# A change to a kernel

A Trainium2 kernel in raw Bass. Each change is traced through the code before it is run; then its result is given, and at the end why.

## The inputs

From the reference program:

~~~python
kernel_name = 'mk_vit_tower_d1_tok_img768_r4_f00210'
~~~

The reference program's inputs, by name, type and shape:

~~~text
x: float32 [16, 3, 64, 64]
L0_tok_W0: float32 [64, 48]
L0_tok_b0: float32 [64]
L0_tok_W1: float32 [64, 192]
L0_tok_b1: float32 [64]
L0_tok_W2: float32 [64, 768]
L0_tok_b2: float32 [64]
L0_tok_Wf: float32 [192, 192]
L0_tok_bf: float32 [192]
L0_tok_idx0: int32 [4096]
L0_tok_idx1: int32 [1024]
L0_tok_idx2: int32 [256]
L0_attn_W_attn: float32 [192, 576]
L0_attn_b_attn: float32 [576]
L0_attn_W_proj: float32 [192, 192]
L0_attn_b_proj: float32 [192]
L0_ffn_weights_in: float32 [21, 192]
L0_ffn_weights_out: float32 [21, 192]
~~~

## The kernel

This version passes the check below. Parts that the changes do not touch are left out, as marked.

~~~python
import concourse.bass as bass
from concourse import mybir
from contextlib import ExitStack
B, CH, IMG = 16, 3, 64
GP, EMB = 16, 64
D = 3 * EMB
S = IMG * IMG // GP
P = 128
TT = S // P
NT = B * TT
H, HS = 12, 16
HALF = D // 2
F0, F1, F2 = CH, 4 * CH, 16 * CH
T1, T2 = S // 4, S // 16
NODES = 21
NCO = 32
EPS = 1e-5
PARTS = 3
KQ = 6 * HS
KM = KQ + 2
G = 3
HG = H // G
SU = 9
SCALE = 0.25
class Image:
    def __init__(self, pair, off):
        self.pair, self.off = pair, off
        number = off if isinstance(pair, int) else None
        self.first, self.second, self.last = number == 0, number == 1, number == B - 1
    def __add__(self, n):
        return Image(self.pair, self.off + n)
    def __sub__(self, n):
        return Image(self.pair, self.off - n)
    def count(self, per, more=0):
        return self.pair * (2 * per) + (self.off * per + more)
def vit_tower_kernel(nc, x0, x1, x2, ix0, ix1, ix2, w0, w1t, w2t, wft, bcol, bf,
# ... lines 37 to 39 left out
    ALU = mybir.AluOpType
    ACT = mybir.ActivationFunctionType
    AX = mybir.AxisListType
    ctx = ExitStack()
    with ctx:
        def sb(name, shape, dt=fp32):
            return ctx.enter_context(nc.sbuf_tensor(name, shape, dt))
        def sem(name):
            return ctx.enter_context(nc.semaphore(name))
        ID = sb("ID", [P, P])
        CARRY = sb("CARRY", [1, 2])
        IDB = sb("IDB", [P, P], bf16)
        MASKQ = sb("MASKQ", [P, 4, P], bf16)
# ... lines 53 to 55 left out
        WFS = sb("WFS", [EMB, 3, D])
        WA = sb("WA", [HALF, 2, 3 * D])
        WP = sb("WP", [HALF, 2, D])
        WIN = sb("WIN", [HALF, 2, NODES])
        WEX = sb("WEX", [NCO, D])
        BC = sb("BC", [EMB, 3])
        BFB = sb("BFB", [P, D])
        BQK = sb("BQK", [HALF, 4])
        BV = sb("BV", [P, D])
        BP = sb("BP", [P, D])
# ... lines 66 to 68 left out
        CB = sb("CB", [P, D])
        C0 = sb("C0", [GP * F0, D])
        HT = sb("HT", [P, NT, D])
        ST = sb("ST", [P, NT, 6])
        MV = sb("MV", [P, NT, 2])
        VE = sb("VE", [P, NT])
        SD = sb("SD", [P, NT])
        RSTD = sb("RSTD", [P, NT])
        NMR = sb("NMR", [P, NT])
        XN = sb("XN", [P, TT, D])
        XNT = sb("XNT", [HALF, 2, S])
        PART = [sb(f"PART{i}", [HALF, 4, S], bf16) for i in range(PARTS)]
        RES = sb("RES", [HALF, 4, S])
        QS = [sb(f"QS{i}", [KM, H, S], bf16) for i in range(2)]
        KS = [sb(f"KS{i}", [KM, H, S], bf16) for i in range(2)]
        VA = [sb(f"VA{i}", [P, TT, H, 32]) for i in range(2)]
        MX = sb("MX", [P, TT, H])
        MP = sb("MP", [P, G, TT, 2, HG], bf16)
        MT = sb("MT", [2 * HG, G, S], bf16)
        OT = sb("OT", [P, 3, S])
        RC = sb("RC", [P, TT, H])
        ON = sb("ON", [P, TT, D])
        ONT = sb("ONT", [HALF, 2, S])
# ... lines 92 to 94 left out
        CO = sb("CO", [P, NT, NCO])
        with ExitStack() as early:
            tok = lambda name, shape, dt=fp32: early.enter_context(nc.sbuf_tensor(name, shape, dt))
# ... lines 98 to 107 left out
            LH = tok("LH", [P, NT, P])
            RH = tok("RH", [P, B, D])
        PT = sb("PT", [P, SU, 512])
        X2 = sb("X2", [P, 4, D])
        X2T = [sb(f"X2T{i}", [HALF, 2, P]) for i in range(4)]
        LG = sb("LG", [P, NT, NODES])
        GE = sb("GE", [P, NT, NODES])
        SG = sb("SG", [P, NT, NODES])
        NS = sb("NS", [P, NT, NODES])
        RE = sb("RE", [P, NT, 22])
        QQ = sb("QQ", [P, NT, 10])
        COT = [sb(f"COT{i}", [NCO, P]) for i in range(4)]
        OUTS = sb("OUTS", [P, 4, 2 * D])
        BANK = [ctx.enter_context(nc.psum_tensor(f"bank{i}", [P, 512], fp32)) for i in range(8)]
# ... lines 122 to 129 left out
        xn_ok, xt_ps, xnt_ok, qk_ps, p0_ok, r_ok, p1_ok, p2_ok = [
            sem(n) for n in ("xn_ok", "xt_ps", "xnt_ok", "qk_ps", "p0_ok", "r_ok", "p1_ok", "p2_ok")]
        stored, stacked = [sem(f"stored_{w}") for w in "qk"], sem("stacked")
        v_ps, v_ok = sem("v_ps"), sem("v_ok")
        s_ps, max_ok, mh_ok, mp_ok, mt_ps, mt_ok = [
            sem(n) for n in ("s_ps", "max_ok", "mh_ok", "mp_ok", "mt_ps", "mt_ok")]
        st_ps, exp_ok, av_ps, ot_ok, m_in, cut_ok, carried = [sem(n) for n in ("st_ps", "exp_ok", "av_ps", "ot_ok", "m_in", "cut_ok", "carried")]
        t1_ps, rc_ok, on_ok, t2_ps, ont_ok, pj_ps, h2_ok = [
            sem(n) for n in ("t1_ps", "rc_ok", "on_ok", "t2_ps", "ont_ok", "pj_ps", "h2_ok")]
# ... lines 139 to 144 left out
        N_CONST = 16
        S_BANK = [0, 1]
        T_BANK = [2, 3]
        O_BANK = [4, 5]
        MA, MB = 6, 7
# ... lines 150 to 152 left out
        def _(sp):
# ... lines 154 to 167 left out
            sp.dma_start(WP[:, :, :], wp.rearrange("(k p) n -> p k n", k=2)).then_inc(ld_const, 16)
            sp.dma_start(WIN[:, :, :], wint.rearrange("(k p) n -> p k n", k=2)).then_inc(ld_const, 16)
            sp.dma_start(WEX[:, :], wext).then_inc(ld_const, 16)
            sp.dma_start(IDB[:, :], identb).then_inc(ld_const, 16)
            sp.dma_start(MASKQ[:, :, :], maskq.rearrange("q (a k) -> q a k", a=1).broadcast_to([P, 4, P])).then_inc(ld_const, 16)
            sp.wait_ge(act_a, 18)
            for b in range(B):
                r = (b % 8) * T2
                sp.dma_start(RH[GP * F0:GP * F0 + T2, b, :], Z2[r:r + T2, b // 8, :]).then_inc(ld_z2, 16)
            def restack(b, par):
                def fixed(value):
                    return value if isinstance(value, int) else sp.snap(value)
                image, half, whole = fixed(b.count(1)), fixed(b.count(2, 1)), fixed(b.count(2, 2))
                in_dram = fixed(b.count(16 * PARTS, 16 * PARTS))
                view = parts[bass.ds(image, 1), :, :, :, :].rearrange("a n (w m) p s -> (a n) w (m p s)", w=2)
                def store(w, n):
                    sp.wait_ge((p0_ok, p1_ok, p2_ok)[n], half if w == 0 else whole)
                    sp.dma_start(parts[bass.ds(image, 1), n, 2 * w:2 * w + 2, :, :].rearrange("a m p s -> p (a m) s"),
                                 PART[n][:, 2 * w:2 * w + 2, :]).then_inc(stored[w], 16)
                def load(w, dst):
                    sp.wait_ge(stored[w], in_dram)
                    row = 0
                    for n in (3, 2, 1):
                        src = view[0:n, w, :] if w else view[3 - n:4 - n, w, :].broadcast_to([n, H * HS * S])
                        sp.dma_start(dst[row:row + n * HS, :, :].rearrange("r h s -> r (h s)"),
                                     src.rearrange("n (d c) -> n d c", d=HS)).then_inc(stacked, 16)
                        row += n * HS
                store(0, 0)
                store(0, 1)
                store(0, 2)
                store(1, 0)
                load(0, QS[par])
                store(1, 1)
                store(1, 2)
                load(1, KS[par])
            for par in range(2):
                restack(Image(0, par), par)
            with sp.Fori(0, (B - 2) // 2) as i:
                for par in range(2):
                    restack(Image(i, 2 + par), par)
            for k in range(NT // 4):
                sp.wait_ge(o_ok, 2 * k + 2)
                sp.dma_start(out[4 * k * P:(4 * k + 4) * P, :].rearrange("(t p) d -> p t d", p=P),
                             OUTS[:, 2 * (k % 2):2 * (k % 2) + 2, :].rearrange("p a (t d) -> p (a t) d", d=D)).then_inc(out_ok[k % 2], 16)
            for n in range(2):
                sp.wait_ge(out_ok[n], 16 * (NT // 8))
        @block.gpsimd
        def _(pool):
# ... lines 216 to 227 left out
            for i in range(2):
# ... lines 229 to 231 left out
                pool.wait_ge(va_init, 4 + 2 * i)
            pool.memset(CARRY[:, :], 0.0).then_inc(va_init, 1)
            pool.memset(CO[:, :, 0:1], 0.0).then_inc(va_init, 1)
            pool.wait_ge(va_init, 8)
            def low(b, w):
                pool.wait_ge(p1_ok, b.count(2, w + 1))
                pool.tensor_tensor(PART[2][:, 2 * w:2 * w + 2, :], RES[:, 2 * w:2 * w + 2, :], PART[1][:, 2 * w:2 * w + 2, :],
                                   ALU.subtract).then_inc(p2_ok, 1)
            def causal(b, g):
                for r in range(3):
                    if r != 1:
                        n = 2 * g + (r == 2)
                        if not (b.first and n == 0):
                            pool.wait_ge(carried, b.count(6, n))
                        pool.wait_ge(exp_ok, b.count(SU, 3 * g + (2 if r == 0 else 3)))
                        pool.tensor_tensor(CARRY[:, 1:2], CARRY[:, 0:1], CARRY[:, 0:1], ALU.add).then_inc(carried, 1)
                    n = 2 if r < 2 else 4
                    e = PT[:, 3 * g + r, :].rearrange("p (h q) -> p h q", h=n)[:, :, 0:P]
                    pool.affine_select(out=e, in_=e, compare_op=ALU.is_ge, fill=0.0, base=0,
                                       pattern=[[0, n], [1, P]], channel_multiplier=-1).then_inc(cut_ok, 1)
            def step(b, has_front, has_back):
                if has_front:
                    low(b + 1, 0)
                if has_back:
                    causal(b - 1, 2)
                if has_front:
                    low(b + 1, 1)
                causal(b, 0)
                causal(b, 1)
            low(Image(0, 0), 0)
            low(Image(0, 0), 1)
            step(Image(0, 0), True, False)
# ... lines 264 to 266 left out
                step(Image(i, 1), True, True)
            step(Image(0, B - 2), True, True)
            step(Image(0, B - 1), False, True)
            causal(Image(0, B - 1), 2)
        @block.scalar
        def _(act):
            act.wait_ge(ld_const, 16 * N_CONST)
            job = 0
            def a_bank():
                return BANK[job % 4]
# ... lines 277 to 301 left out
            def front(b):
                act.wait_ge(xt_ps, b.count(1, 1))
                nc.scalar.copy(XNT[:, :, :], BANK[MB][0:HALF, :].rearrange("p (k s) -> p k s", k=2)).then_inc(xnt_ok, 1)
            def first_part(b, w):
                act.wait_ge(qk_ps, b.count(2, w + 1))
                if not b.first:
                    act.wait_ge(stored[w], b.count(16 * PARTS))
                for m in range(2):
                    ins = nc.scalar.activation(PART[0][:, 2 * w + m, :], BANK[MB][0:HALF, m * S:(m + 1) * S],
                                               ACT.Identity, bias=BQK[:, 2 * w + m:2 * w + m + 1])
                ins.then_inc(p0_ok, 1)
            def middle(b, w):
                act.wait_ge(r_ok, b.count(2, w + 1))
                nc.scalar.copy(PART[1][:, 2 * w:2 * w + 2, :], RES[:, 2 * w:2 * w + 2, :]).then_inc(p1_ok, 1)
            def outputs_t(b):
                act.wait_ge(t2_ps, b.count(1, 1))
                nc.scalar.copy(ONT[:, :, :], BANK[MA][0:HALF, :].rearrange("p (k s) -> p k s", k=2)).then_inc(ont_ok, 1)
            def out_group(b, late):
                if not b.first and not late:
                    act.wait_ge(t1_ps, b.count(2))
                if late:
                    act.wait_ge(av_ps, b.count(3, 3))
                    nc.scalar.copy(OT[:, 2, :], BANK[O_BANK[1]][:, 0:S]).then_inc(ot_ok, 1)
                else:
                    act.wait_ge(av_ps, b.count(3, 2))
                    nc.scalar.copy(OT[:, 0:2, :], BANK[O_BANK[0]][:, :].rearrange("p (g s) -> p g s", g=2)).then_inc(ot_ok, 1)
            def exps(b, par, g):
                for v in range(3 * g, 3 * g + 3):
                    act.wait_ge(st_ps, b.count(SU, v + 1))
                    if not b.first and v % 3 == 0:
                        act.wait_ge(av_ps, (b - 1).count(3, g + 1))
                    nc.scalar.activation(PT[:, v, :], BANK[T_BANK[(SU * par + v) % 2]][:, :], ACT.Exp, scale=SCALE).then_inc(exp_ok, 1)
            def maxima(b, par, g):
                act.wait_ge(mt_ps, b.count(G, g + 1))
                bank = MA if g == 0 else MB
                nc.scalar.copy(MT[:, g, :], BANK[bank][0:2 * HG, 0:S // 2].bitcast(bf16)).then_inc(mt_ok, 1)
                act.wait_ge(mt_ok, b.count(G, g + 1))
                for part in range(2):
                    act.dma_start(QS[par][KQ + part:KQ + part + 1, HG * g:HG * (g + 1), :],
                                  MT[HG * part:HG * (part + 1), g, :]).then_inc(m_in, 16)
            def step(b, par, has_ahead, has_front, has_back):
                if has_front:
                    first_part(b + 1, 0)
                if has_back:
                    out_group(b - 1, False)
                if has_front:
                    middle(b + 1, 0)
                if has_back:
                    exps(b - 1, 1 - par, 2)
                if has_front:
                    first_part(b + 1, 1)
                maxima(b, par, 0)
                if has_front:
                    middle(b + 1, 1)
                if has_back:
                    out_group(b - 1, True)
                exps(b, par, 0)
                maxima(b, par, 1)
                if has_back:
                    outputs_t(b - 1)
                exps(b, par, 1)
                maxima(b, par, 2)
                if has_ahead:
                    front(b + 2)
            front(Image(0, 0))
            for w in range(2):
                first_part(Image(0, 0), w)
                middle(Image(0, 0), w)
            front(Image(0, 1))
            step(Image(0, 0), 0, True, True, False)
            step(Image(0, 1), 1, True, True, True)
            with act.Fori(1, B // 2 - 1) as i:
                step(Image(i, 0), 0, True, True, True)
                step(Image(i, 1), 1, True, True, True)
            step(Image(0, B - 2), 0, False, True, True)
            step(Image(0, B - 1), 1, False, False, True)
            last = Image(0, B - 1)
            out_group(last, False)
            exps(last, 1, 2)
            out_group(last, True)
            outputs_t(last)
            act.wait_ge(var_ok, 2)
            nc.scalar.activation(SD[:, :], VE[:, :], ACT.Sqrt).then_inc(sd_ok, 1)
            for k in range(NT):
                act.wait_ge(x2t_ps, k + 1)
                if k >= 4:
                    act.wait_ge(lg_ps, k - 3)
# ... lines 389 to 397 left out
        def _(dve):
# ... lines 399 to 447 left out
            def norm(b):
                if not b.first:
                    dve.wait_ge(xt_ps, b.count(1))
                for t in range(TT):
                    k = b.count(TT, t)
                    ins = nc.vector.tensor_scalar(XN[:, t, :], HT[:, bass.ds(k, 1), :].rearrange("p a d -> p (a d)"),
                                                  RSTD[:, bass.ds(k, 1)], NMR[:, bass.ds(k, 1)], ALU.mult, ALU.add)
                ins.then_inc(xn_ok, 1)
            def row_max(b, par, u):
                dve.wait_ge(s_ps, b.count(SU, u + 1))
                if u % 3 == 0 and not b.first:
                    dve.wait_ge(mp_ok, (b - 1).count(G, u // 3 + 1))
                bank = BANK[S_BANK[(SU * par + u) % 2]]
                g, r = u // 3, u % 3
                if r == 0:
                    nc.vector.reduce_max(MX[:, 0, HG * g:HG * (g + 1)], bank[:, :].rearrange("p (h k) -> p h k", h=4), AX.X).then_inc(max_ok, 1)
                else:
                    nc.vector.reduce_max(MX[:, 1, HG * g + 2 * r - 2:HG * g + 2 * r], bank[:, :].rearrange("p (h k) -> p h k", h=2), AX.X).then_inc(max_ok, 1)
            def rest(b, w):
                dve.wait_ge(p0_ok, b.count(2, w + 1))
                if not b.first:
                    dve.wait_ge(p2_ok, (b - 1).count(2, w + 1))
                for m in range(2):
                    ins = nc.vector.scalar_tensor_tensor(RES[:, 2 * w + m, :], BANK[MB][0:HALF, m * S:(m + 1) * S],
                                                         BQK[:, 2 * w + m:2 * w + m + 1], PART[0][:, 2 * w + m, :], ALU.add, ALU.subtract)
                ins.then_inc(r_ok, 1)
            def values(b, par):
                dve.wait_ge(v_ps, b.count(1, 1))
                if not (b.first or b.second):
                    dve.wait_ge(av_ps, (b - 1).count(3))
                for t in range(TT):
                    ins = nc.vector.tensor_tensor(VA[par][:, t, :, 0:HS], BANK[MB][:, t * D:(t + 1) * D].rearrange("p (h d) -> p h d", h=H),
                                                  BV[:, :].rearrange("p (h d) -> p h d", h=H), ALU.add)
                ins.then_inc(v_ok, 1)
            def normalise(b, t):
                dve.wait_ge(t1_ps, b.count(2, t + 1))
                o = BANK[T1_BANK[t]][:, 0:3 * P].rearrange("p (h c) -> p h c", h=H)
                nc.vector.reciprocal(RC[:, t, :], o[:, :, HS]).then_inc(rc_ok, 1)
                dve.wait_ge(rc_ok, b.count(2, t + 1))
                nc.vector.tensor_tensor(ON[:, t, :].rearrange("p (h c) -> p h c", h=H), o[:, :, 0:HS],
                                        RC[:, t, :].rearrange("p (h a) -> p h a", a=1).broadcast_to([P, H, HS]), ALU.mult).then_inc(on_ok, 1)
            def minus_max(b, g):
                dve.wait_ge(max_ok, b.count(SU, 3 * g + 3))
                if not b.first:
                    dve.wait_ge(mt_ps, (b - 1).count(G, g + 1))
                mx = MX[:, :, HG * g:HG * (g + 1)]
                nc.vector.tensor_scalar(MP[:, g, :, 0, :], mx, -1.0, None, ALU.mult).then_inc(mh_ok, 1)
                dve.wait_ge(mh_ok, b.count(G, g + 1))
                nc.vector.scalar_tensor_tensor(MP[:, g, :, 1, :], mx, -1.0, MP[:, g, :, 0, :], ALU.mult, ALU.subtract).then_inc(mp_ok, 1)
            def residual(b):
                dve.wait_ge(pj_ps, b.count(1, 1))
                hv = HT[:, bass.ds(b.count(TT), TT), :]
                nc.vector.tensor_tensor(H2[:, :, :], BANK[MA][:, 0:2 * D].rearrange("p (t d) -> p t d", t=2), hv, ALU.add).then_inc(h2_ok, 1)
                dve.wait_ge(h2_ok, b.count(2, 1))
                nc.vector.tensor_tensor(H2[:, :, :], H2[:, :, :], BP[:, :].rearrange("p (a d) -> p a d", a=1).broadcast_to([P, 2, D]),
                                        ALU.add).then_inc(h2_ok, 1)
                dve.wait_ge(h2_ok, b.count(2, 2))
                for t in range(TT):
                    nc.vector.bn_stats(ST2[:, t, :], H2[:, t, :]).then_inc(st2_ok, 1)
                dve.wait_ge(st2_ok, b.count(2, 2))
                nc.vector.tensor_scalar(hv, H2[:, :, :], 1.0, None, ALU.mult)
                for t in range(TT):
                    nc.vector.bn_aggr(MV2[:, t, :], ST2[:, t, :]).then_inc(mv2_ok, 1)
                dve.wait_ge(mv2_ok, b.count(2, 2))
                nc.vector.tensor_scalar(MV[:, bass.ds(b.count(TT), TT), :], MV2[:, :, :], 1.0, None, ALU.mult).then_inc(mvh_ok, 1)
            def step(b, par, has_ahead, has_front, has_back):
                row_max(b, par, 0)
                row_max(b, par, 1)
                if has_front:
                    rest(b + 1, 0)
                row_max(b, par, 2)
                minus_max(b, 0)
                if has_front:
                    rest(b + 1, 1)
                row_max(b, par, 3)
                row_max(b, par, 4)
                row_max(b, par, 5)
                minus_max(b, 1)
                if has_back:
                    normalise(b - 1, 0)
                    normalise(b - 1, 1)
                row_max(b, par, 6)
                row_max(b, par, 7)
                if has_front:
                    values(b + 1, 1 - par)
                row_max(b, par, 8)
                minus_max(b, 2)
                if has_ahead:
                    norm(b + 2)
                if has_back:
                    residual(b - 1)
            dve.wait_ge(nmr_ok, 1)
            norm(Image(0, 0))
            rest(Image(0, 0), 0)
            rest(Image(0, 0), 1)
            values(Image(0, 0), 0)
            norm(Image(0, 1))
            step(Image(0, 0), 0, True, True, False)
            step(Image(0, 1), 1, True, True, True)
            with dve.Fori(1, B // 2 - 1) as i:
                step(Image(i, 0), 0, True, True, True)
                step(Image(i, 1), 1, True, True, True)
            step(Image(0, B - 2), 0, False, True, True)
            step(Image(0, B - 1), 1, False, False, True)
            normalise(Image(0, B - 1), 0)
            normalise(Image(0, B - 1), 1)
            residual(Image(0, B - 1))
            dve.wait_ge(mvh_ok, B)
            rstd(2)
            dve.wait_ge(nmr_ok, 2)
            for k in range(NT):
                if k >= 4:
                    dve.wait_ge(x2t_ps, k - 3)
                nc.vector.tensor_scalar(X2[:, k % 4, :], HT[:, k, :], RSTD[:, k:k + 1], NMR[:, k:k + 1], ALU.mult, ALU.add).then_inc(x2_ok, 1)
                if k % 8 == 7 and k > 8:
                    g = k // 8 - 1
# ... lines 564 to 599 left out
        def _(pe):
# ... lines 601 to 680 left out
            def xn_t(b):
                pe.wait_ge(xn_ok, b.count(1, 1))
                if b.second:
                    pe.wait_ge(v_ok, 1)
                elif not b.first:
                    pe.wait_ge(mt_ok, (b - 2).count(G, G))
                for k in range(2):
                    for t in range(TT):
                        ins = nc.tensor.transpose(BANK[MB][0:HALF, k * S + t * P:k * S + (t + 1) * P], XN[:, t, k * HALF:(k + 1) * HALF], ID[:, :])
                ins.then_inc(xt_ps, 1)
            def qk(b, w):
                pe.wait_ge(xnt_ok, b.count(1, 1))
                if w == 1:
                    pe.wait_ge(r_ok, b.count(2, 1))
                for m in range(2):
                    for k in range(2):
                        ins = nc.tensor.matmul(BANK[MB][0:HALF, m * S:(m + 1) * S], WA[:, k, (2 * w + m) * HALF:(2 * w + m + 1) * HALF],
                                               XNT[:, k, :], start=k == 0, stop=k == 1)
                ins.then_inc(qk_ps, 1)
            def v_proj(b):
                if b.first:
                    pe.wait_ge(r_ok, 2)
                else:
                    pe.wait_ge(mt_ok, (b - 1).count(G, 2))
                for t in range(TT):
                    for k in range(2):
                        ins = nc.tensor.matmul(BANK[MB][:, t * D:(t + 1) * D], XNT[:, k, t * P:(t + 1) * P], WA[:, k, 2 * D:3 * D],
                                               start=k == 0, stop=k == 1)
                ins.then_inc(v_ps, 1)
            def scores(b, par, u):
# ... lines 711 to 718 left out
                if r == 0:
                    for j in range(HG):
                        h = HG * g + j
                        nc.tensor.matmul(bank[:, j * P:(j + 1) * P], QS[par][0:KQ, h, 0:P], KS[par][0:KQ, h, 0:P], start=j == 0, stop=False)
                    nc.tensor.matmul(bank[:, :], IDB[:, :], MASKQ[:, :, :].rearrange("p a k -> p (a k)"), start=False, stop=True).then_inc(s_ps, 1)
                else:
                    for j in range(2):
                        h = HG * g + 2 * (r - 1) + j
                        nc.tensor.matmul(bank[:, j * S:(j + 1) * S], QS[par][0:KQ, h, P:S], KS[par][0:KQ, h, :], start=j == 0, stop=False)
                    nc.tensor.matmul(bank[:, :].rearrange("p (h k) -> p h k", h=2)[:, :, P:S], IDB[:, :], MASKQ[:, 0:2, :],
                                     start=False, stop=True).then_inc(s_ps, 1)
            def max_t(b, g):
                pe.wait_ge(mp_ok, b.count(G, g + 1))
                bank = MA if g == 0 else MB
                if g == 0 and not (b.first or b.second):
                    pe.wait_ge(h2_ok, (b - 1).count(2))
                if g == 1 and not b.last:
                    pe.wait_ge(r_ok, b.count(2, 4))
                if g == 2 and not b.last:
                    pe.wait_ge(v_ok, b.count(1, 2))
                if g > 0 and b.last:
                    pe.wait_ge(mt_ok, b.count(G, 0 if g == 1 else 2))
                for t in range(TT):
                    ins = nc.tensor.transpose(BANK[bank][0:2 * HG, t * P // 2:(t + 1) * P // 2].bitcast(bf16),
                                              MP[:, g, t, :, :].rearrange("p a h -> p (a h)"), IDB[:, :])
                ins.then_inc(mt_ps, 1)
            def scores_t(b, par, v):
                if b.first:
                    if v >= 2:
                        pe.wait_ge(exp_ok, v - 1)
                else:
                    pe.wait_ge(exp_ok, b.count(SU, v - 1))
                bank = BANK[T_BANK[(SU * par + v) % 2]]
                g, r = v // 3, v % 3
                if r == 0:
                    pe.wait_ge(m_in, b.count(G * 32, 32 * (g + 1)))
                if r < 2:
                    for j in range(2):
                        h = HG * g + 2 * r + j
# ... lines 758 to 763 left out
            def weighted(b, par, g):
                pe.wait_ge(cut_ok, b.count(SU, 3 * g + 3))
                if g == 0 and not b.first:
                    pe.wait_ge(ot_ok, (b - 1).count(2, 1))
                if g == 2 and not b.first:
                    pe.wait_ge(on_ok, b.count(2))
                if g == 0:
                    pe.wait_ge(v_ok, b.count(1, 1))
                bank = BANK[O_BANK[g // 2]]
                c = (g % 2) * S
                for j in range(4):
                    nc.tensor.matmul(bank[32 * j:32 * j + 32, c:c + S], VA[par][:, 0, 4 * g + j, :],
                                     PT[:, 3 * g + j // 2, (j % 2) * S:(j % 2 + 1) * S], start=True, stop=False, skip_group_check=True)
                for j in range(4):
                    ins = nc.tensor.matmul(bank[32 * j:32 * j + 32, c + P:c + S], VA[par][:, 1, 4 * g + j, :],
                                           PT[:, 3 * g + 2, j * P:(j + 1) * P], start=False, stop=True, skip_group_check=True)
                ins.then_inc(av_ps, 1)
            def out_t(b, t):
                pe.wait_ge(ot_ok, b.count(2, 2))
                if t == 1:
                    pass
                elif b.last:
                    pe.wait_ge(h2_ok, b.count(2))
                else:
                    pe.wait_ge(mt_ok, b.count(G, G + 1))
                for g in range(3):
                    ins = nc.tensor.transpose(BANK[T1_BANK[t]][:, g * P:(g + 1) * P], OT[:, g, t * P:(t + 1) * P], ID[:, :])
                ins.then_inc(t1_ps, 1)
# ... lines 792 to 796 left out
                ins.then_inc(t2_ps, 1)
            def project(b):
                pe.wait_ge(ont_ok, b.count(1, 1))
                for t in range(TT):
                    for k in range(2):
                        ins = nc.tensor.matmul(BANK[MA][:, t * D:(t + 1) * D], ONT[:, k, t * P:(t + 1) * P], WP[:, k, :], start=k == 0, stop=k == 1)
                ins.then_inc(pj_ps, 1)
            def step(b, par, has_ahead, has_front, has_back):
                pe.wait_ge(stacked, b.count(6 * 16, 6 * 16))
                scores(b, par, 0)
                scores(b, par, 1)
                if has_front:
                    qk(b + 1, 0)
                if has_back:
                    weighted(b - 1, 1 - par, 1)
                scores(b, par, 2)
                if has_back:
                    scores_t(b - 1, 1 - par, 6)
                    scores_t(b - 1, 1 - par, 7)
                if has_front:
                    qk(b + 1, 1)
                max_t(b, 0)
                if has_back:
                    scores_t(b - 1, 1 - par, 8)
                scores(b, par, 3)
                scores(b, par, 4)
                if has_back:
                    weighted(b - 1, 1 - par, 2)
                scores(b, par, 5)
                scores_t(b, par, 0)
                scores_t(b, par, 1)
                if has_back:
                    out_t(b - 1, 0)
                    out_t(b - 1, 1)
                max_t(b, 1)
                scores(b, par, 6)
                scores_t(b, par, 2)
                scores(b, par, 7)
                if has_front:
                    v_proj(b + 1)
                if has_back:
                    on_t(b - 1)
                scores(b, par, 8)
                scores_t(b, par, 3)
                scores_t(b, par, 4)
                max_t(b, 2)
                weighted(b, par, 0)
                if has_back:
                    project(b - 1)
                scores_t(b, par, 5)
                if has_ahead:
                    xn_t(b + 2)
            xn_t(Image(0, 0))
            qk(Image(0, 0), 0)
            qk(Image(0, 0), 1)
            v_proj(Image(0, 0))
            xn_t(Image(0, 1))
            step(Image(0, 0), 0, True, True, False)
            step(Image(0, 1), 1, True, True, True)
            with pe.Fori(1, B // 2 - 1) as i:
                step(Image(i, 0), 0, True, True, True)
                step(Image(i, 1), 1, True, True, True)
            step(Image(0, B - 2), 0, False, True, True)
            step(Image(0, B - 1), 1, False, False, True)
            last = Image(0, B - 1)
            weighted(last, 1, 1)
            for v in range(6, 9):
                scores_t(last, 1, v)
            weighted(last, 1, 2)
            out_t(last, 0)
            out_t(last, 1)
# ... lines 868 to 914 left out
def kernel(x, L0_tok_W0, L0_tok_b0, L0_tok_W1, L0_tok_b1, L0_tok_W2, L0_tok_b2, L0_tok_Wf, L0_tok_bf,
# ... lines 916 to 925 left out
    def by_width(a):
        return a.reshape(a.shape[:-1] + (2, H, HS)).swapaxes(-1, -2).reshape(a.shape)
# ... lines 928 to 952 left out
    args = [nc.dram_tensor(n, a.shape, mybir.dt.from_np(a.dtype), kind="ExternalInput").ap() for n, a in arrays.items()]
    out = nc.dram_tensor("out", (B * S, D), mybir.dt.float32, kind="ExternalOutput").ap()
    parts = nc.dram_tensor("parts", (B, PARTS, 4, HALF, S), mybir.dt.bfloat16, kind="Internal").ap()
# ... lines 956 to 959 left out
~~~

## The check

Each version is built for the chip and then run in the instruction-level simulator with its race detector on. The run must end, and the outputs must be finite and agree with the reference within bounds. A version can fail by a data race, a semaphore race, a deadlock, NaN or inf, wrong values, a read of memory that it has not written, or a refusal by the build. The simulator fills memory that was never written with NaN and refuses most reads of bytes that still belong to an earlier tile.

## Change 1, to the kernel above

~~~diff
--- before.py
+++ after.py
@@ -26,7 +26,7 @@
     def __init__(self, pair, off):
         self.pair, self.off = pair, off
         number = off if isinstance(pair, int) else None
-        self.first, self.second, self.last = number == 0, number == 1, number == B - 1
+        self.first, self.second, self.late, self.last = number == 0, number == 1, number == B - 2, number == B - 1
     def __add__(self, n):
         return Image(self.pair, self.off + n)
     def __sub__(self, n):
@@ -174,37 +174,52 @@
             for b in range(B):
                 r = (b % 8) * T2
                 sp.dma_start(RH[GP * F0:GP * F0 + T2, b, :], Z2[r:r + T2, b // 8, :]).then_inc(ld_z2, 16)
-            def restack(b, par):
+            def step(b, par, has_front, has_own=True):
                 def fixed(value):
                     return value if isinstance(value, int) else sp.snap(value)
-                image, half, whole = fixed(b.count(1)), fixed(b.count(2, 1)), fixed(b.count(2, 2))
-                in_dram = fixed(b.count(16 * PARTS, 16 * PARTS))
-                view = parts[bass.ds(image, 1), :, :, :, :].rearrange("a n (w m) p s -> (a n) w (m p s)", w=2)
+                f = b + 1
+                image, half, whole = fixed(f.count(1)), fixed(f.count(2, 1)), fixed(f.count(2, 2))
+                in_dram = fixed(f.count(16 * PARTS, 16 * PARTS))
+                in_rows = [fixed(b.count(G, g + 1)) for g in range(G)] if has_own else None
+                view = parts[bass.ds(image, 1), :, :, :, :].rearrange("a n (w m) p s -> (a n) w (m p s)", w=2) if has_front else None
                 def store(w, n):
-                    sp.wait_ge((p0_ok, p1_ok, p2_ok)[n], half if w == 0 else whole)
-                    sp.dma_start(parts[bass.ds(image, 1), n, 2 * w:2 * w + 2, :, :].rearrange("a m p s -> p (a m) s"),
-                                 PART[n][:, 2 * w:2 * w + 2, :]).then_inc(stored[w], 16)
+                    if has_front:
+                        sp.wait_ge((p0_ok, p1_ok, p2_ok)[n], half if w == 0 else whole)
+                        sp.dma_start(parts[bass.ds(image, 1), n, 2 * w:2 * w + 2, :, :].rearrange("a m p s -> p (a m) s"),
+                                     PART[n][:, 2 * w:2 * w + 2, :]).then_inc(stored[w], 16)
                 def load(w, dst):
-                    sp.wait_ge(stored[w], in_dram)
-                    row = 0
-                    for n in (3, 2, 1):
-                        src = view[0:n, w, :] if w else view[3 - n:4 - n, w, :].broadcast_to([n, H * HS * S])
-                        sp.dma_start(dst[row:row + n * HS, :, :].rearrange("r h s -> r (h s)"),
-                                     src.rearrange("n (d c) -> n d c", d=HS)).then_inc(stacked, 16)
-                        row += n * HS
+                    if has_front:
+                        sp.wait_ge(stored[w], in_dram)
+                        row = 0
+                        for n in (3, 2, 1):
+                            src = view[0:n, w, :] if w else view[3 - n:4 - n, w, :].broadcast_to([n, H * HS * S])
+                            sp.dma_start(dst[row:row + n * HS, :, :].rearrange("r h s -> r (h s)"),
+                                         src.rearrange("n (d c) -> n d c", d=HS)).then_inc(stacked, 16)
+                            row += n * HS
+                def maxima(g):
+                    if has_own:
+                        sp.wait_ge(mt_ok, in_rows[g])
+                        sp.dma_start(QS[par][KQ:KM, HG * g:HG * (g + 1), :],
+                                     MT[:, g, :]).then_inc(m_in, 16)
                 store(0, 0)
                 store(0, 1)
+                maxima(0)
                 store(0, 2)
                 store(1, 0)
-                load(0, QS[par])
                 store(1, 1)
+                load(0, QS[1 - par])
                 store(1, 2)
-                load(1, KS[par])
-            for par in range(2):
-                restack(Image(0, par), par)
-            with sp.Fori(0, (B - 2) // 2) as i:
-                for par in range(2):
-                    restack(Image(i, 2 + par), par)
+                maxima(1)
+                load(1, KS[1 - par])
+                maxima(2)
+            step(Image(0, -1), 1, True, False)
+            step(Image(0, 0), 0, True)
+            step(Image(0, 1), 1, True)
+            with sp.Fori(1, B // 2 - 1) as i:
+                step(Image(i, 0), 0, True)
+                step(Image(i, 1), 1, True)
+            step(Image(0, B - 2), 0, True)
+            step(Image(0, B - 1), 1, False)
             for k in range(NT // 4):
                 sp.wait_ge(o_ok, 2 * k + 2)
                 sp.dma_start(out[4 * k * P:(4 * k + 4) * P, :].rearrange("(t p) d -> p t d", p=P),
@@ -237,27 +252,29 @@
                 pool.wait_ge(p1_ok, b.count(2, w + 1))
                 pool.tensor_tensor(PART[2][:, 2 * w:2 * w + 2, :], RES[:, 2 * w:2 * w + 2, :], PART[1][:, 2 * w:2 * w + 2, :],
                                    ALU.subtract).then_inc(p2_ok, 1)
-            def causal(b, g):
-                for r in range(3):
-                    if r != 1:
-                        n = 2 * g + (r == 2)
-                        if not (b.first and n == 0):
-                            pool.wait_ge(carried, b.count(6, n))
-                        pool.wait_ge(exp_ok, b.count(SU, 3 * g + (2 if r == 0 else 3)))
-                        pool.tensor_tensor(CARRY[:, 1:2], CARRY[:, 0:1], CARRY[:, 0:1], ALU.add).then_inc(carried, 1)
+            def causal(b, g, own):
+                n = 2 * g + own
+                if not (b.first and n == 0):
+                    pool.wait_ge(carried, b.count(6, n))
+                pool.wait_ge(exp_ok, b.count(SU, 3 * g + 2 + own))
+                pool.tensor_tensor(CARRY[:, 1:2], CARRY[:, 0:1], CARRY[:, 0:1], ALU.add).then_inc(carried, 1)
+                for r in ([0, 1], [2])[own]:
                     n = 2 if r < 2 else 4
                     e = PT[:, 3 * g + r, :].rearrange("p (h q) -> p h q", h=n)[:, :, 0:P]
                     pool.affine_select(out=e, in_=e, compare_op=ALU.is_ge, fill=0.0, base=0,
                                        pattern=[[0, n], [1, P]], channel_multiplier=-1).then_inc(cut_ok, 1)
             def step(b, has_front, has_back):
+                if has_back:
+                    causal(b - 1, 2, 0)
                 if has_front:
                     low(b + 1, 0)
                 if has_back:
-                    causal(b - 1, 2)
+                    causal(b - 1, 2, 1)
                 if has_front:
                     low(b + 1, 1)
-                causal(b, 0)
-                causal(b, 1)
+                for g in range(2):
+                    causal(b, g, 0)
+                    causal(b, g, 1)
             low(Image(0, 0), 0)
             low(Image(0, 0), 1)
             step(Image(0, 0), True, False)
@@ -267,7 +284,8 @@
                 step(Image(i, 1), True, True)
             step(Image(0, B - 2), True, True)
             step(Image(0, B - 1), False, True)
-            causal(Image(0, B - 1), 2)
+            causal(Image(0, B - 1), 2, 0)
+            causal(Image(0, B - 1), 2, 1)
         @block.scalar
         def _(act):
             act.wait_ge(ld_const, 16 * N_CONST)
@@ -325,59 +343,61 @@
                 else:
                     act.wait_ge(av_ps, b.count(3, 2))
                     nc.scalar.copy(OT[:, 0:2, :], BANK[O_BANK[0]][:, :].rearrange("p (g s) -> p g s", g=2)).then_inc(ot_ok, 1)
-            def exps(b, par, g):
-                for v in range(3 * g, 3 * g + 3):
-                    act.wait_ge(st_ps, b.count(SU, v + 1))
-                    if not b.first and v % 3 == 0:
-                        act.wait_ge(av_ps, (b - 1).count(3, g + 1))
-                    nc.scalar.activation(PT[:, v, :], BANK[T_BANK[(SU * par + v) % 2]][:, :], ACT.Exp, scale=SCALE).then_inc(exp_ok, 1)
-            def maxima(b, par, g):
+            def exp(b, par, v):
+                act.wait_ge(st_ps, b.count(SU, v + 1))
+                if not b.first and v % 3 == 0:
+                    act.wait_ge(av_ps, (b - 1).count(3, v // 3 + 1))
+                nc.scalar.activation(PT[:, v, :], BANK[T_BANK[(SU * par + v) % 2]][:, :], ACT.Exp, scale=SCALE).then_inc(exp_ok, 1)
+            def maxima(b, g):
                 act.wait_ge(mt_ps, b.count(G, g + 1))
                 bank = MA if g == 0 else MB
                 nc.scalar.copy(MT[:, g, :], BANK[bank][0:2 * HG, 0:S // 2].bitcast(bf16)).then_inc(mt_ok, 1)
-                act.wait_ge(mt_ok, b.count(G, g + 1))
-                for part in range(2):
-                    act.dma_start(QS[par][KQ + part:KQ + part + 1, HG * g:HG * (g + 1), :],
-                                  MT[HG * part:HG * (part + 1), g, :]).then_inc(m_in, 16)
-            def step(b, par, has_ahead, has_front, has_back):
+            def step(b, par, has_ahead, has_front, has_back, has_old):
                 if has_front:
                     first_part(b + 1, 0)
                 if has_back:
+                    exp(b - 1, 1 - par, 6)
+                    exp(b - 1, 1 - par, 7)
                     out_group(b - 1, False)
                 if has_front:
                     middle(b + 1, 0)
                 if has_back:
-                    exps(b - 1, 1 - par, 2)
+                    exp(b - 1, 1 - par, 8)
                 if has_front:
                     first_part(b + 1, 1)
-                maxima(b, par, 0)
+                maxima(b, 0)
                 if has_front:
                     middle(b + 1, 1)
                 if has_back:
                     out_group(b - 1, True)
-                exps(b, par, 0)
-                maxima(b, par, 1)
+                exp(b, par, 0)
+                exp(b, par, 1)
+                maxima(b, 1)
+                exp(b, par, 2)
                 if has_back:
                     outputs_t(b - 1)
-                exps(b, par, 1)
-                maxima(b, par, 2)
+                exp(b, par, 3)
+                exp(b, par, 4)
                 if has_ahead:
                     front(b + 2)
+                maxima(b, 2)
+                exp(b, par, 5)
             front(Image(0, 0))
             for w in range(2):
                 first_part(Image(0, 0), w)
                 middle(Image(0, 0), w)
             front(Image(0, 1))
-            step(Image(0, 0), 0, True, True, False)
-            step(Image(0, 1), 1, True, True, True)
+            step(Image(0, 0), 0, True, True, False, False)
+            step(Image(0, 1), 1, True, True, True, False)
             with act.Fori(1, B // 2 - 1) as i:
-                step(Image(i, 0), 0, True, True, True)
-                step(Image(i, 1), 1, True, True, True)
-            step(Image(0, B - 2), 0, False, True, True)
-            step(Image(0, B - 1), 1, False, False, True)
+                step(Image(i, 0), 0, True, True, True, True)
+                step(Image(i, 1), 1, True, True, True, True)
+            step(Image(0, B - 2), 0, False, True, True, True)
+            step(Image(0, B - 1), 1, False, False, True, True)
             last = Image(0, B - 1)
+            for v in range(6, 9):
+                exp(last, 1, v)
             out_group(last, False)
-            exps(last, 1, 2)
             out_group(last, True)
             outputs_t(last)
             act.wait_ge(var_ok, 2)
@@ -498,6 +518,8 @@
                 dve.wait_ge(pj_ps, b.count(1, 1))
                 hv = HT[:, bass.ds(b.count(TT), TT), :]
                 nc.vector.tensor_tensor(H2[:, :, :], BANK[MA][:, 0:2 * D].rearrange("p (t d) -> p t d", t=2), hv, ALU.add).then_inc(h2_ok, 1)
+            def residual_bias(b):
+                hv = HT[:, bass.ds(b.count(TT), TT), :]
                 dve.wait_ge(h2_ok, b.count(2, 1))
                 nc.vector.tensor_tensor(H2[:, :, :], H2[:, :, :], BP[:, :].rearrange("p (a d) -> p a d", a=1).broadcast_to([P, 2, D]),
                                         ALU.add).then_inc(h2_ok, 1)
@@ -510,48 +532,53 @@
                     nc.vector.bn_aggr(MV2[:, t, :], ST2[:, t, :]).then_inc(mv2_ok, 1)
                 dve.wait_ge(mv2_ok, b.count(2, 2))
                 nc.vector.tensor_scalar(MV[:, bass.ds(b.count(TT), TT), :], MV2[:, :, :], 1.0, None, ALU.mult).then_inc(mvh_ok, 1)
-            def step(b, par, has_ahead, has_front, has_back):
+            def step(b, par, has_ahead, has_front, has_back, has_old):
                 row_max(b, par, 0)
                 row_max(b, par, 1)
                 if has_front:
                     rest(b + 1, 0)
                 row_max(b, par, 2)
                 minus_max(b, 0)
+                row_max(b, par, 3)
                 if has_front:
                     rest(b + 1, 1)
-                row_max(b, par, 3)
                 row_max(b, par, 4)
+                if has_old:
+                    residual(b - 2)
                 row_max(b, par, 5)
                 minus_max(b, 1)
                 if has_back:
                     normalise(b - 1, 0)
                     normalise(b - 1, 1)
                 row_max(b, par, 6)
+                if has_ahead:
+                    norm(b + 2)
                 row_max(b, par, 7)
                 if has_front:
                     values(b + 1, 1 - par)
                 row_max(b, par, 8)
                 minus_max(b, 2)
-                if has_ahead:
-                    norm(b + 2)
-                if has_back:
-                    residual(b - 1)
+                if has_old:
+                    residual_bias(b - 2)
             dve.wait_ge(nmr_ok, 1)
             norm(Image(0, 0))
             rest(Image(0, 0), 0)
             rest(Image(0, 0), 1)
             values(Image(0, 0), 0)
             norm(Image(0, 1))
-            step(Image(0, 0), 0, True, True, False)
-            step(Image(0, 1), 1, True, True, True)
+            step(Image(0, 0), 0, True, True, False, False)
+            step(Image(0, 1), 1, True, True, True, False)
             with dve.Fori(1, B // 2 - 1) as i:
-                step(Image(i, 0), 0, True, True, True)
-                step(Image(i, 1), 1, True, True, True)
-            step(Image(0, B - 2), 0, False, True, True)
-            step(Image(0, B - 1), 1, False, False, True)
+                step(Image(i, 0), 0, True, True, True, True)
+                step(Image(i, 1), 1, True, True, True, True)
+            step(Image(0, B - 2), 0, False, True, True, True)
+            step(Image(0, B - 1), 1, False, False, True, True)
+            residual(Image(0, B - 2))
+            residual_bias(Image(0, B - 2))
             normalise(Image(0, B - 1), 0)
             normalise(Image(0, B - 1), 1)
             residual(Image(0, B - 1))
+            residual_bias(Image(0, B - 1))
             dve.wait_ge(mvh_ok, B)
             rstd(2)
             dve.wait_ge(nmr_ok, 2)
@@ -683,13 +710,15 @@
                 if b.second:
                     pe.wait_ge(v_ok, 1)
                 elif not b.first:
-                    pe.wait_ge(mt_ok, (b - 2).count(G, G))
+                    pe.wait_ge(v_ok, (b - 1).count(1, 1))
                 for k in range(2):
                     for t in range(TT):
                         ins = nc.tensor.transpose(BANK[MB][0:HALF, k * S + t * P:k * S + (t + 1) * P], XN[:, t, k * HALF:(k + 1) * HALF], ID[:, :])
                 ins.then_inc(xt_ps, 1)
             def qk(b, w):
                 pe.wait_ge(xnt_ok, b.count(1, 1))
+                if w == 0 and not (b.first or b.second):
+                    pe.wait_ge(mt_ok, (b - 2).count(G, G))
                 if w == 1:
                     pe.wait_ge(r_ok, b.count(2, 1))
                 for m in range(2):
@@ -727,15 +756,18 @@
                         nc.tensor.matmul(bank[:, j * S:(j + 1) * S], QS[par][0:KQ, h, P:S], KS[par][0:KQ, h, :], start=j == 0, stop=False)
                     nc.tensor.matmul(bank[:, :].rearrange("p (h k) -> p h k", h=2)[:, :, P:S], IDB[:, :], MASKQ[:, 0:2, :],
                                      start=False, stop=True).then_inc(s_ps, 1)
-            def max_t(b, g):
+            def max_t(b, g, has_ahead=False):
                 pe.wait_ge(mp_ok, b.count(G, g + 1))
                 bank = MA if g == 0 else MB
                 if g == 0 and not (b.first or b.second):
-                    pe.wait_ge(h2_ok, (b - 1).count(2))
+                    pe.wait_ge(ont_ok, (b - 1).count(1))
                 if g == 1 and not b.last:
                     pe.wait_ge(r_ok, b.count(2, 4))
                 if g == 2 and not b.last:
-                    pe.wait_ge(v_ok, b.count(1, 2))
+                    if has_ahead:
+                        pe.wait_ge(xnt_ok, b.count(1, 3))
+                    else:
+                        pe.wait_ge(v_ok, b.count(1, 2))
                 if g > 0 and b.last:
                     pe.wait_ge(mt_ok, b.count(G, 0 if g == 1 else 2))
                 for t in range(TT):
@@ -751,7 +783,7 @@
                 bank = BANK[T_BANK[(SU * par + v) % 2]]
                 g, r = v // 3, v % 3
                 if r == 0:
-                    pe.wait_ge(m_in, b.count(G * 32, 32 * (g + 1)))
+                    pe.wait_ge(m_in, b.count(G * 16, 16 * (g + 1)))
                 if r < 2:
                     for j in range(2):
                         h = HG * g + 2 * r + j
@@ -782,10 +814,10 @@
                 pe.wait_ge(ot_ok, b.count(2, 2))
                 if t == 1:
                     pass
-                elif b.last:
-                    pe.wait_ge(h2_ok, b.count(2))
+                elif b.first:
+                    pe.wait_ge(mt_ok, b.count(G, G + 1))
                 else:
-                    pe.wait_ge(mt_ok, b.count(G, G + 1))
+                    pe.wait_ge(h2_ok, (b - 1).count(2, 1))
                 for g in range(3):
                     ins = nc.tensor.transpose(BANK[T1_BANK[t]][:, g * P:(g + 1) * P], OT[:, g, t * P:(t + 1) * P], ID[:, :])
                 ins.then_inc(t1_ps, 1)
@@ -797,40 +829,43 @@
                 ins.then_inc(t2_ps, 1)
             def project(b):
                 pe.wait_ge(ont_ok, b.count(1, 1))
+                if not b.last and not b.late:
+                    pe.wait_ge(mt_ok, b.count(G, 2 * G + 1))
                 for t in range(TT):
                     for k in range(2):
                         ins = nc.tensor.matmul(BANK[MA][:, t * D:(t + 1) * D], ONT[:, k, t * P:(t + 1) * P], WP[:, k, :], start=k == 0, stop=k == 1)
                 ins.then_inc(pj_ps, 1)
-            def step(b, par, has_ahead, has_front, has_back):
+            def step(b, par, has_ahead, has_front, has_back, has_old):
                 pe.wait_ge(stacked, b.count(6 * 16, 6 * 16))
                 scores(b, par, 0)
                 scores(b, par, 1)
                 if has_front:
                     qk(b + 1, 0)
                 if has_back:
+                    scores_t(b - 1, 1 - par, 6)
+                    scores_t(b - 1, 1 - par, 7)
                     weighted(b - 1, 1 - par, 1)
                 scores(b, par, 2)
                 if has_back:
-                    scores_t(b - 1, 1 - par, 6)
-                    scores_t(b - 1, 1 - par, 7)
+                    scores_t(b - 1, 1 - par, 8)
                 if has_front:
                     qk(b + 1, 1)
                 max_t(b, 0)
-                if has_back:
-                    scores_t(b - 1, 1 - par, 8)
                 scores(b, par, 3)
                 scores(b, par, 4)
+                if has_old:
+                    project(b - 2)
                 if has_back:
                     weighted(b - 1, 1 - par, 2)
                 scores(b, par, 5)
                 scores_t(b, par, 0)
                 scores_t(b, par, 1)
+                scores(b, par, 6)
                 if has_back:
                     out_t(b - 1, 0)
                     out_t(b - 1, 1)
+                scores_t(b, par, 2)
                 max_t(b, 1)
-                scores(b, par, 6)
-                scores_t(b, par, 2)
                 scores(b, par, 7)
                 if has_front:
                     v_proj(b + 1)
@@ -839,29 +874,29 @@
                 scores(b, par, 8)
                 scores_t(b, par, 3)
                 scores_t(b, par, 4)
-                max_t(b, 2)
-                weighted(b, par, 0)
-                if has_back:
-                    project(b - 1)
-                scores_t(b, par, 5)
                 if has_ahead:
                     xn_t(b + 2)
+                weighted(b, par, 0)
+                scores_t(b, par, 5)
+                max_t(b, 2, has_ahead)
             xn_t(Image(0, 0))
             qk(Image(0, 0), 0)
             qk(Image(0, 0), 1)
             v_proj(Image(0, 0))
             xn_t(Image(0, 1))
-            step(Image(0, 0), 0, True, True, False)
-            step(Image(0, 1), 1, True, True, True)
+            step(Image(0, 0), 0, True, True, False, False)
+            step(Image(0, 1), 1, True, True, True, False)
             with pe.Fori(1, B // 2 - 1) as i:
-                step(Image(i, 0), 0, True, True, True)
-                step(Image(i, 1), 1, True, True, True)
-            step(Image(0, B - 2), 0, False, True, True)
-            step(Image(0, B - 1), 1, False, False, True)
+                step(Image(i, 0), 0, True, True, True, True)
+                step(Image(i, 1), 1, True, True, True, True)
+            step(Image(0, B - 2), 0, False, True, True, True)
+            step(Image(0, B - 1), 1, False, False, True, True)
             last = Image(0, B - 1)
+            scores_t(last, 1, 6)
+            scores_t(last, 1, 7)
             weighted(last, 1, 1)
-            for v in range(6, 9):
-                scores_t(last, 1, v)
+            scores_t(last, 1, 8)
+            project(Image(0, B - 2))
             weighted(last, 1, 2)
             out_t(last, 0)
             out_t(last, 1)
~~~

### Trace

1. Hunks, in order.
 - `Image` gains `late` (image B-2 = 14).
 - SP `restack` becomes `step`. It handles f = b+1 and also issues the `m_in` DMA from MT to QS[par]. It touches PART, `parts`, QS/KS[1-par], `stored`, `stacked`, `mt_ok`, `m_in`.
 - Pool `causal` is split into own=0 and own=1 (CARRY, PT, `carried`, `exp_ok`, `cut_ok`).
 - ACT: single `exp`, `maxima` without DMA, new order.
 - DVE: `residual` is split and runs for b-2; `norm` and `rest` move.
 - PE: new waits in `xn_t`, `qk`, `max_t`, `scores_t`, `out_t`, `project`; new order; `project` runs for b-2. Banks MA=6, MB=7, T, O.

2. `Image`. Symbolic images have `number = None`, so `late` is False. In the loop, i = 1..6 gives b = 2..13 and `project` targets 0..11. Steps 14 and 15 project 12 and 13, which are not late. The tail projects 14, where `late` drops a wait on a nonexistent image 16. Correct.

3. SP calls: b=-1 (f=0, QS[0]), 0, 1, the loop 2..13, 14 (f=15, QS[1]), 15 (maxima only). Every image is stored once and gets three row DMAs. At b=-1 `in_rows` is None and unused. At b=15 `view` is None and unused. Does the extra `snap` count matter? There are 7 per step against 4 before; the printed lines show no limit.

4. New DMA `QS[par][KQ:KM, HG*g:HG*(g+1), :]` from `MT[:, g, :]`: 2x4x256 against 8x256 elements. MP is laid out "(a h)", so MT partition 4*part+h maps to row part, head h, which is the flat order of the destination. Both sides step partitions in dim 0 only, as the Trainium skill's DMA page requires. The unequal shapes resemble the load's `[n*HS, H*S]` against `[n, 16, H*S]`, although there the split side is DRAM. Values are as before.

5. Can `m_in >= 16(g+1)` be met by mixed increments? The Trainium skill's DMA page warns about two DMAs in flight on one semaphore. DMA g=1 needs `mt_ok` from max_t(b,1), which follows scores_t(b,0) with its wait on g=0. DMA g=2 needs max_t(b,2), after scores_t(b,3). DMA (b+1,0) needs max_t(b+1,0), after scores_t(b,6). Only one is ever in flight. Total per image is 48 = G*16, matching the new wait.

6. Does `load(0, QS[1-par])` overwrite data that scores_t(b-1,8) still reads? The load follows store(1,0), which waits p0_ok = 2(b+1)+2. That increment comes from first_part(b+1,1), which on ACT follows exp(b-1,8) and waits on qk(b+1,1), itself after scores_t(b-1,8) on PE. KS is later still. `stacked` of the next image needs qk in PE step b+1, past the previous `stacked` wait. `stored[w]` totals are each consumed in full before the next three stores.

7. MT reuse: ACT maxima(b,g) waits mt_ps from max_t(b,g), which follows scores_t(b-1,3g), and that waited for the earlier DMA. The removed ACT self-wait on `mt_ok` is replaced by SP's wait.

8. Pool. own=0 waits exp_ok 3g+2 and cuts r=0,1; own=1 waits 3g+3 and cuts r=2. `carried` runs n = 0,1,2,3 in step b and 4,5 in step b+1. `cut_ok` still reaches 9b+3g+3. Does low(b+1,0) behind causal(b-1,2,0) block? It needs exp 6 and 7, which ACT runs before middle(b+1,0). No cycle.

9. Bank MA in PE step b, for b=5:
 - max_t(5,0) waits ont_ok 4, so outputs_t(3) has read MA.
 - project(3) waits ont_ok 4 and mt_ok 3*3+7 = 16, which is maxima(5,0).
 - out_t(4,0) waits h2_ok 2*3+1 = 7, the first add of residual(3), its only MA reader.
 - on_t(4) is partly left out. outputs_t(4) then raises ont_ok to 5, which max_t(6,0) waits on.

 Starts: max_t(1,0) follows scores_t(0,0), whose m_in wait implies maxima(0,0). out_t(0,0) waits mt_ok 4 = maxima(1,0). out_t(1,0) waits h2_ok 1. Tail: project(14) waits ont_ok 15; out_t(15,0) waits h2_ok 29. DVE runs residual(14) before normalise(15), so this arrives.

10. Bank MB, b=5:
 - qk(6,0) waits mt_ok 3*4+3 = 15, maxima(4,2).
 - qk(6,1) waits r_ok 13.
 - max_t(5,1) waits r_ok 14.
 - v_proj(6) waits mt_ok 17.
 - xn_t(7) waits v_ok 7, which is values(6).
 - max_t(5,2) waits xnt_ok 8, which is front(7).

 qk(1,0) follows xnt_ok 2. At b=14 max_t(14,2) takes the v_ok 16 branch. At b=15, mt_ok 45 and 47. Each previous reader is covered. XNT is rewritten by front(b+2) only after xt_ps, and v_proj(b+1) is earlier on PE, whose matmuls complete in order by the Trainium skill's TensorE page.

11. Deadlock: DVE residual(b-2) sits before row_max 5 and waits for project(b-2). Project needs maxima(b,0) on ACT.
 - ACT first passes first_part(b+1,0), exp 6 and 7, out_group (weighted(b-1,1)), middle(b+1,0), exp 8, first_part(b+1,1).
 - These need rest(b+1,0), after row_max 1, and minus_max(b,0), after row_max 2. Both are earlier on DVE.
 - PE reaches project after scores 3 and 4. The waits of `scores` are left out; the double bank suggests they need row_max 1 and 2.

 No edge returns to row_max 5.

12. Rest of the cycle search.
 - normalise(b-1) needs out_t, hence out_group late, weighted(b-1,2), causal(b-1,2,1): all available before it. Scores(b,6) before out_t would reuse row_max 4's bank, which is earlier than normalise.
 - scores_t(b,2) needs exp(b,0), after out_group late; then max_t(b,1), maxima 1, v_proj, on_t, outputs_t follow in matching order.
 - SP maxima(b,1) waits behind p2_ok whole; pool's low(b+1,1) needs only middle(b+1,1) and exp 8.
 - PE xn_t(b+2) needs norm(b+2), after row_max 6, and values(b+1), after row_max 7.
 - ACT front(b+2), maxima 2, exp 5 match PE xn_t, scores_t 5 (exp_ok 9b+4), max_t 2.
 - SP maxima(b,0) sits before store(0,2). ACT's `stored` wait for that image comes in the next step, so nothing loops.

13. ONT, ON, OT. project(b-2) reads ONT before on_t(b-1) on PE, and outputs_t(b-1) waits t2_ps after that. OT is rewritten after t1_ps as before. H2: residual_bias(13) is followed by residual(14). The last H2 reader there, `tensor_scalar(hv, H2...)`, precedes the bn_aggr pair that `mv2_ok` waits for on a strict FIFO engine. residual_bias keeps its h2_ok 2b+1 and 2b+2 waits. Does norm(b+2) collide with HT writes? It reads image b+2 while the bias writes image b-2.

14. VA and the O banks: values(b+1) waits av_ps 3b, met by weighted(b-1,2) earlier in PE step b. weighted(b,0) waits ot_ok 2(b-1)+1. weighted(b-1,2) waits on_ok for image b-2. PT rewrites keep their av_ps waits. The tail orders scores_t 6, 7, weighted 1, scores_t 8 match ACT's exp 6, 7, 8 and the pool's last two causals.

15. Weighing. No fault was found in the printed lines. The riskiest new access is project(b-2) writing MA between max_t(b,0) and out_t(b-1,0). It is closed by `pe.wait_ge(mt_ok, b.count(G, 2 * G + 1))` and `pe.wait_ge(h2_ok, (b - 1).count(2, 1))`. Residual doubt lies in the merged 2x4 against 8 row DMA and the unseen waits in `scores` and `on_t`. The forecast is a pass.

Verdict before the run: it passes the check (chance of passing: 86 in 100).

### Result

The version passed the check.

## Why change 1 passed

A near version failed with a data race:

~~~text
PsumBankConflict: PSUM bank conflict (core 0): Activation READ(bank7) and the earlier PE WRITE(bank7) both use PSUM bank 7, partitions 0-31, and nothing orders them: the earlier instruction is PE instruction #263 and engine Activation is only synchronized with PE instructions through #251.
Prior Instruction I-2644 :  PE Matmult out=[dt.float32@bank7_set+256:[[512, 96], [1, 256]]] in=[dt.float32@XNT_set+256:[[512, 96], [1, 256]], dt.float32@WA_set+672:[[1152, 96], [1, 96]]] start_tensor_calc=False stop_tensor_calc=True tile_size=(128, 128) tile_position=(0, 0)  update:S[qk_ps]++1
[cut]
~~~

From that version to this one:

~~~diff
--- before.py
+++ after.py
@@ -718,4 +718,6 @@
             def qk(b, w):
                 pe.wait_ge(xnt_ok, b.count(1, 1))
+                if w == 0 and not (b.first or b.second):
+                    pe.wait_ge(mt_ok, (b - 2).count(G, G))
                 if w == 1:
                     pe.wait_ge(r_ok, b.count(2, 1))
~~~

The easiest place to break was bank 7 (`MB`) between two steps. `max_t(b, 2, has_ahead)` is now the last block of the PE step, after `xn_t(b + 2)`. The next step soon issues `qk(b + 2, 0)`, and its old wait on `xnt_ok` is already met by a `front` that precedes `maxima(b, 2)` on ACT. Before the change, `xn_t` carried the `mt_ok` wait on that copy; now it waits on `v_ok`. The added `pe.wait_ge(mt_ok, (b - 2).count(G, G))` in `qk` restores the order: qk(6,0) needs mt_ok 15, which is maxima(4,2).

The near version lacks only those two lines. Its message names a PE matmul into bank 7 that updates `qk_ps`. Its `WA_set+672` is k=1 (576) plus 96, so w=0, m=1: exactly the `w == 0` call. The ACT reader is likely the `nc.scalar.copy(MT[:, g, :], ...)` of g=2; the message does not print it.

The deciding rule, that two engines on one bank and quadrant must be ordered, comes from the message and from the Trainium skill's PSUM page. The other MB and MA handovers traced above have waits in the printed code, except that those of `on_t` are left out. The simulator pass does not settle behaviour on a chip (not run).

The trace in hindsight. The forecast was right. Step 10 decided it: "qk(6,0) waits mt_ok 3*4+3 = 15, maxima(4,2)" is the very wait the near version lacked. Step 15 ranked the MA access as riskiest, while the near run shows the MB one; both were closed by quoted waits. The recounted values hold: mt_ok 16 and 17, h2_ok 7 and 29, xnt_ok 8, m_in 48 per image.

The pass settles, for the simulator, the merged row DMA of step 4, the snap count of step 3 and the deadlock search of steps 11 and 12. Steps 11 and 12 leaned on the left-out waits of `scores`, and step 9 on the left-out parts of `on_t` and on the unprinted `T1_BANK`.

To carry over. When a reordering moves a PSUM bank's last writer behind the block whose wait used to cover its reader, check that the next writer of that bank waits on that reader's own semaphore, at the count of its last read, or has passed a wait that implies it.
